# A change to a kernel

A Trainium2 kernel in raw Bass. Each change is traced through the code before it is run; then its result is given, and at the end why.

## The inputs

From the reference program:

~~~python
kernel_name = 'mk_adj_preln_d4_adj_64_9318b7'
~~~

The reference program's inputs, by name, type and shape:

~~~text
x: float32 [4096, 64]
adj: float32 [4096, 4096]
L0_gnn_t: float32 [1]
L1_gnn_W: float32 [2, 128, 64]
L2_gnn_weight: float32 [64, 64]
L2_gnn_bias: float32 [64]
L3_gnn_t: float32 [1]
L3_gnn_B: float32 [64, 64]
L3_gnn_W1: float32 [65, 256]
L3_gnn_b1: float32 [256]
L3_gnn_W2: float32 [256, 64]
L3_gnn_b2: float32 [64]
~~~

## The kernel

This version passes the check below. Parts that the changes do not touch are left out, as marked.

~~~python
from contextlib import ExitStack
import numpy as np
import concourse.bass as bass
from concourse import mybir
ALU = mybir.AluOpType
ACT = mybir.ActivationFunctionType
AX_X = mybir.AxisListType.X
F32 = mybir.dt.float32
F16 = mybir.dt.float16
BF16 = mybir.dt.bfloat16
U16 = mybir.dt.uint16
P = 128
N = 4096
D = 64
NT = N // P
W = 512
NC = N // W
TQ = 2
NQ = NT // TQ
BLK = TQ * W
CH = 4 * D
# ... lines 22 to 24 left out
L0, L1A, L1B, L2, L3 = range(5)
# ... lines 26 to 39 left out
def ch(p, c):
    return NC - 1 - c if p in (L1A, L2) else c
# ... lines 42 to 48 left out
LAND = 6
IN_SLOT = {}
LOADS = {(_p, _c): [] for _p in range(5) for _c in range(NC)}
def assign_slots():
    held = [None] * LAND
    uses = [[] for _ in range(LAND)]
    last = [-1] * LAND
    came = [0] * LAND
    for p in range(5):
        for c in range(NC):
            order = pair_order(p, c)
            here = [(p * NC + c) * PAIRS + i for i in range(PAIRS)]
            for slot in range(LAND):
                if held[slot] and held[slot][0] == ch(p, c):
                    i = order.index(held[slot][1])
                    last[slot] = here[i]
                    uses[slot].append((p, c, i))
                    IN_SLOT[p, c, i] = (slot, came[slot])
            for i, k in enumerate(order):
                if (ch(p, c), 2 * k) in CACHE_SLOT or (p, c, i) in IN_SLOT:
                    continue
                slot = last.index(min(last))
                came[slot] += 1
                LOADS[p, c].append((k, slot, tuple(uses[slot])))
                held[slot], uses[slot], last[slot] = (ch(p, c), k), [(p, c, i)], here[i]
                IN_SLOT[p, c, i] = (slot, came[slot])
assign_slots()
SCALE = 4096.0
NEIGH = 100
BIT = 128.0
L2_UNSCALE = 2.0 ** (127 - NEIGH) / SCALE
COLS = {}
_at = 0
for _name, _n in (("hop0", P), ("hop1", P), ("l2w", P), ("bT", P), ("w1t", 2),
                  ("b1", 2), ("t", 1), ("bias", D), ("ident", P), ("join", D), ("full", 1),
# ... lines 84 to 87 left out
LATE_FROM = COLS["w1"][0]
def sweep_no(p, c, i=NQ - 1):
    return NQ * (NC * SWEEPS.index(p) + c) + i
def nat_no(p, c, i=0):
    return {L0: c, L1A: 8 + c, L1B: 16 + 2 * c + i, L2: 32 + 2 * c + i, L3: 48 + c}[p]
def copied_no(p, c, i=0):
    return {L0: c, L1B: 8 + 2 * c + i}[p]
def tr_no(p, c):
    return {L0: c, L1B: 8 + c, L2: 16 + c}[p]
TOTALS = {L1A: (1, 2, 3, 4, 7, 9, 10, 11, 12, 15), L1B: (0, 5, 6, 8, 13, 14)}
def totals_at(p, c):
    return [b for b in range(NQ) if block_at(p, c, b) in TOTALS.get(p, ())]
def totalled_no(p, c, b):
    first, second = (TQ * len(TOTALS[k]) for k in (L1A, L1B))
    at = TQ * totals_at(p, c).index(b) + TQ
# ... lines 103 to 105 left out
def tanh_no(p, c):
    return {L1A: c, L1B: 8 + c}[p]
def row_no(p, c):
    return {L0: c, L1B: 8 + c, L2: 16 + c, L3: 24 + c}[p]
def rows_in_no(p, c):
    return {L1B: c, L3: 8 + c}[p]
# ... lines 112 to 114 left out
    return PRO_GROUPS + row_no(p, c)
MASKS = 8
LEAD = 6
LAG = 3
COUNTS_FIRST = {8 + _i: (2 * _i, 2 * _i + 1) for _i in range(7)}
COUNTS_FIRST[NQ - 1] = (NQ - 2,)
# ... lines 121 to 131 stand in the diff
def evac_no(c, b):
    on_dve = b in evac_on_dve(c)
    return sum((k in evac_on_dve(i)) == on_dve for i in range(c + 1) for k in range(b if i == c else NQ))
HT_PE = {L0: "turn", L1B: "turn", L2: 7}
HT_ACT = {L0: "turned", L1B: "turned", L2: 7}
ROWS_AT = 12
ROW_STAGES = {"rows": 4, "hidden": 2, "tanh0": 5, "tanh1": 6, "intra": 9}
ROW_STAGES_0 = {"rows": 11, "hidden": 9, "tanh0": 12, "tanh1": 13, "intra": 15}
STAGES_L0 = {0: 0, 1: 2, "part": 4, "stack": 6, 3: 7, 4: 9, "counts": 10, 5: 11, "weights": 12, 6: 13, 7: 15,
             "left": 16, "turn": 17, "turned": 17, "left out": 18, "hop": 19, "hopped": 20}
STAGES_L1A = {1: 2, "added": 4, "tanh": 6, "hop": 8, "hopped": 10}
STAGES_L2 = {0: 2, "join0": 4, "join1": 5, 4: 5, 5: 7, 6: 10, 7: 13, 8: 15}
STAGES_L1B = {1: 3, "added": 5, "tanh": 6, 3: 7, 4: 8, 5: 10, "turn": 12, "turned": 13, 6: 14, 8: 15}
QUICK = {L1A: {0: 0, 1: 1, 3: 1, 4: 1, 5: 1, 6: 2, 7: 5, "turn": 10, "turned": 10, "hop": 11, "hopped": 12, "part": 13,
               "stack": 14},
         L1B: {1: 1, "added": 2, "tanh": 3, "hop": 5, "hopped": 6},
         L2: {"tanh": 0, 4: 0, 5: 2, "turn": 8, "turned": 9, 6: 10, 7: 10, 8: 11,
              "row sums": 12},
         L3: {0: 0, 1: 1, 4: 3, 5: 5, 6: 6, 7: 8, 8: 10}}
def rows_by_sync(p, c):
    return p == L2 and c < NC - 1
ROWS_KEPT = {6: 5, 8: 4, 9: 6, 10: 3, 12: 2, 14: 1}
LEFT_L1A = {"counts": 2, "weights": 3, "left": 5, "left out": 7}
SUM_STAGES = {"sums": 3, "result": 7, "store": 11}
def stages_after(p, c, b, before, before2):
    def at_block(stages, e):
        return [(k, e) for k, at in stages.items() if at == b]
    if p != L0 and c == 0:
        found = at_block({k: at - NQ for k, at in STAGES_L0.items()}, before2) if p == L1A else []
# ... lines 161 to 163 left out
        return found + at_block({"rows": ROWS_AT}, (p, c)) if p == L1B else found
    if p == L3:
        return at_block(SUM_STAGES, before) + at_block(ROW_STAGES, (p, c))
    if p == L1B:
        return at_block(STAGES_L1B, before) + at_block({"rows": ROWS_AT}, (p, c))
    stages = {L0: STAGES_L0, L1A: STAGES_L1A, L2: STAGES_L2}[p]
    found = at_block({k: at - NQ for k, at in stages.items()}, before2) if before2 else []
# ... lines 171 to 187 left out
def gnn_kernel(nc, x_in, adj_in, left_in_d, wts_in, tri_in, out):
    x1_d = nc.dram_tensor("x1_rows", (P, NT * D), F32, kind="Internal").ap()
    x3_d = nc.dram_tensor("x3_rows", (P, NT * D), F32, kind="Internal").ap()
    left_d = nc.dram_tensor("left_weights", (NC, NT, W), U16, kind="Internal").ap()
    hT_d = nc.dram_tensor("rows_transposed", (NC, P, 2 * P), F32, kind="Internal").ap()
    counts_d = nc.dram_tensor("counts", (NC, NT, W), BF16, kind="Internal").ap()
    rows_from = {L1B: x1_d, L3: x3_d}
    rows_to = {L0: x1_d, L2: x3_d, L3: out}
    with ExitStack() as ctx:
# ... lines 197 to 204 left out
        X = [sb(f"X{i}", [P, NT * D], F32) for i in range(2)]
        uS = sb("uS", [P, MASKS * BLK], BF16)
        wS = sb("wS", [P, WRING * BLK], F16)
        wts = sb("wts", [P, LATE_FROM], F32)
        triA = sb("triA", [P, P], BF16)
        later = sb("later", [P, P], BF16)
        lowS = sb("lowS", [NT, 2 * W], U16)
        countS = sb("countS", [2 * NT, W], BF16)
        accS = sb("accS", [P, W], F32)
        rowsT = sb("rowsT", [P, 2 * P], F32)
        natS = sb("natS", [P, CH], F32)
        xin = sb("xin", [P, CH], F32)
        zS = sb("zS", [P, CH], F32)
        tS = sb("tS", [P, CH], F32)
        hS = sb("hS", [P, CH], F32)
        rowsum = sb("rowsum", [P, NT], F32)
# ... lines 221 to 225 left out
        def totals(c):
            return uS[:, :].bitcast(F32)[:, c * W:(c + 1) * W]
        Z = wS[:, :].bitcast(F32)
        loS = later[0:NT, :].bitcast(F16)
        loadjS = lowS[:, :].bitcast(F32)
        partS = rowsT[:, :].bitcast(BF16)
        lomostS = partS[0:NT, :].bitcast(U16)
        loweightS = countS[NT:2 * NT, :].bitcast(U16)
        late_wts = wS[:, :].bitcast(F32)[:, 2 * W:2 * W + NCOLS - LATE_FROM]
        hidS = uS[:, :].bitcast(F32)[:, 0:2 * W]
        sideS = uS[:, :].bitcast(F32)[:, 2 * W:2 * W + 2 * CH]
# ... lines 237 to 240 left out
        x_all = X[1][:, :]
        pro_stats = tri_f[:, 2 * P:2 * P + 4 * NT]
        def pro_stat(k, g, n=1):
            return pro_stats[:, k * NT + g * 8:k * NT + (g + n) * 8]
        def pro_group(t, g, n=1):
            return t[:, g * 8 * D:(g + n) * 8 * D]
# ... lines 247 to 253 stand in the diff
        x_first_in, x_rest_in = sem("x_first_in"), sem("x_rest_in")
        swept = sem("swept")
        totalled, folded = sem("totalled"), sem("folded")
        sums_done, rowsum_ready = sem("sums_done"), sem("rowsum_ready")
        acc_evac = sem("acc_evac")
        nat_done, nat_evac, copy_used = sem("nat_done"), sem("nat_evac"), sem("copy_used")
        tr_done, tr_evac = sem("tr_done"), sem("tr_evac")
# ... lines 261 to 280 left out
        left_rows = sem("left_rows")
# ... lines 282 to 287 left out
        def wt(name, lo=0, hi=None, rows=(0, P)):
            a, b = COLS[name]
            of, at = (wts, 0) if a < LATE_FROM else (late_wts, LATE_FROM)
            return of[rows[0]:rows[1], a + lo - at:(b if hi is None else a + hi) - at]
        part_sums = wt("hop0")
        def tile(x, t):
            return x[:, t * D:(t + 1) * D]
        def chunk(x, c):
            return x[:, c * CH:(c + 1) * CH]
        def halves(c, lo):
            v = X[1][:, c * CH:(c + 1) * CH].bitcast(F16).rearrange("p (t w) -> p t w", w=2 * D)
            return v[:, :, lo:lo + D]
        def tile16(t):
            return X[1][:, t * D:(t + 1) * D].bitcast(F16)
        def block_of(p, c, b):
            what = (ch(p, c), block_at(p, c, b))
# ... lines 304 to 308 left out
        def wait_landed(eng, p, c, b, first=False):
            k, q = ch(p, c), block_at(p, c, b)
# ... lines 311 to 313 left out
            elif p == L0 or first:
                i = cached_pairs(k).index(q // 2)
                eng.wait_ge(cached_in[i], 16 * (cached_before(k, i) + 1))
        def masks(b):
            return uS[:, (b % MASKS) * BLK:(b % MASKS + 1) * BLK]
        def weights(b):
            return wS[:, (b % WRING) * BLK:(b % WRING + 1) * BLK]
        def left_weights(c):
            return lowS[:, (c % 2) * W:(c % 2 + 1) * W]
        def rows_t(j):
# ... lines 324 to 341 stand in the diff
            return col.rearrange("p (t o) -> p t o", o=1).to_broadcast([P, col.shape[1], D])
        def over_tiles(name):
            return wt(name).rearrange("p (o d) -> p o d", o=1).to_broadcast([P, 4, D])
        def weights_out(eng, ops, c, b):
            n = NQ * c + b
            eng.wait_ge(tri_done, n + 1)
            if n >= WRING:
                eng.wait_ge(w_used, n - WRING + 1)
# ... lines 350 to 356 stand in the diff
            else:
                ops.activation(w, of, ACT.Relu).then_inc(w_ready, 1)
        def counts_of(g):
            c, k = g // PAIRS, pair_order(L2, g // PAIRS)[g % PAIRS]
            at = (2 * g) % MASKS * BLK
            return (uS[LAST:P, at:at + 2 * BLK].rearrange("o (t w) -> o t w", w=W),
                    counts_d[ch(L2, c), 4 * k:4 * k + 4, :].rearrange("(o t) w -> o t w", o=1))
        def rows_load(eng, p, c):
            made = {L1B: L0, L3: L2}[p]
            if p == L3 and c:
                eng.wait_ge(side_ready, c)
            elif p == L3 or c:
                eng.wait_ge(copy_used, copied_no(L1B, NC - 1 if p == L3 else c - 1) + 1)
            eng.wait_ge(rows_out, 16 * (rows_out_no(made, ch(made, ch(p, c))) + 1))
            eng.dma_start(xin[:, :], chunk(rows_from[p], ch(p, c))).then_inc(rows_in, 16)
        def rows_store(eng, p, c):
            if p == L0:
                eng.wait_ge(rows_ready, c + 1)
            else:
                eng.wait_ge(nat_evac, nat_no(p, c) + 1)
            eng.dma_start(chunk(rows_to[p], ch(p, c)), zS[:, :]).then_inc(rows_out, 16)
        block = ctx.enter_context(nc.Block())
        @block.sync
        def _(sp):
            sp.dma_start(pro_group(x_all, 0), pro_group(x_in, 0)).then_inc(x_first_in, 16)
            sp.dma_start(pro_group(x_all, 1, PRO_GROUPS - 1), pro_group(x_in, 1, PRO_GROUPS - 1)).then_inc(x_rest_in, 16)
            sp.dma_start(wts[:, :], wts_in[:, 0:LATE_FROM]).then_inc(wts_in_s, 16)
            sp.dma_start(tri_f[:, 0:2 * P], tri_in).then_inc(tri_in_s, 16)
            def counts_for(g):
                sp.wait_ge(folded, 4 * g + 4)
                sp.dma_start(*counts_of(g)).then_inc(counts_in[g % (MASKS // 2)], 16)
            def left_adjacency(c):
                if c:
                    sp.wait_ge(left_made, c)
                sp.dma_start(loadjS, left_in_d[:, c * W:(c + 1) * W]).then_inc(left_adj, 16)
            def left_over(c):
                if c >= 2:
                    sp.wait_ge(weighed, c - 1)
# ... lines 395 to 402 stand in the diff
            def rows_back(c):
                sp.wait_ge(hT_out, 16 * (ch(L2, c) + 1))
                if c < 3:
                    sp.wait_ge(w_used, NQ * NC - WRING + c % 2 + 1)
                else:
                    sp.wait_ge(hidden_done, c - 1)
                sp.dma_start(hidden_rows(c), hT_d[c]).then_inc(hT_in[c % 2], 16)
# ... lines 410 to 421 left out
            def step(p, c, before, before2):
                if p == L1B and c >= NC - 3:
                    if c == NC - 3:
                        sp.wait_ge(counts_out, 16 * NC)
                    counts_for(c - NC + 3)
                if p == L2 and c == 0:
                    sp.wait_ge(left_out, 16 * NC)
# ... lines 429 to 431 left out
                if p == L3 and c == 0:
                    rows_store(sp, L2, NC - 2)
# ... lines 434 to 444 left out
                for j, (k, slot, uses) in enumerate(LOADS[p, c]):
                    load(p, c, k)
                    if p == L1B and c >= 3 and j == 1:
# ... lines 448 to 450 left out
                    if p == L2 and c >= 2 and j == 3:
                        rows_store(sp, L2, c - 2)
# ... lines 453 to 457 left out
                if (p, c) == (L3, 0):
                    sp.wait_ge(w_used, NQ * NC)
                    sp.dma_start(late_wts, wts_in[:, LATE_FROM:NCOLS]).then_inc(late_wts_in, 16)
                    rows_back(1)
                    rows_back(2)
            def rows_of(p, c, k):
                at = (ch(p, c) * PAIRS + k) * P
                return adj_in[at:at + P, :]
            def keep_pair(c, k):
                i = cached_pairs(c).index(k)
                at = CACHE_SLOT[c, 2 * k]
                if at >= late_at:
                    sp.wait_ge(swept, sweep_no(L0, 0) + 1)
                    sp.wait_ge(const_ready, 1)
                if c:
                    sp.wait_ge(cached_in[i], 16 * cached_before(c, i))
                sp.dma_start(cache[:, at * BLK:(at + 2) * BLK], rows_of(L0, c, k)).then_inc(cached_in[i], 16)
            def load(p, c, k):
                slot, uses = {what[0]: what[1:] for what in LOADS[p, c]}[k]
                for pp, pc, i in uses:
                    if pp != L2:
                        sp.wait_ge(swept, sweep_no(pp, pc, 2 * i + 1) + 1)
                    if pp in (L0, L2):
                        sp.wait_ge(u_ready, mask_no(pp, pc, 2 * i + 1) + 1)
                    for b in (2 * i, 2 * i + 1):
                        if b in totals_at(pp, pc):
                            sp.wait_ge(totalled, totalled_no(pp, pc, b))
                sp.dma_start(land[:, slot, :], rows_of(p, c, k)).then_inc(landed[slot], 16)
            sweep_steps(step, lambda before: None)
        @block.gpsimd
        def _(pool):
# ... lines 489 to 492 left out
            def layernorm(p, c):
                m = row_no(p, c)
                pool.wait_ge(rows_centred, m + 1)
                nc.gpsimd.tensor_tensor(hS[:, :], tS[:, :], tS[:, :], ALU.mult).then_inc(rows_squared, 1)
                inverse_root(norm_no(p, c), 4)
                pool.wait_ge(rstd_ready, norm_no(p, c) + 1)
                nc.gpsimd.tensor_tensor(rows4(tS), rows4(tS), spread(rstd[:, 0:4]), ALU.mult).then_inc(rows_scaled, 1)
            def side(c):
                out = sideS[:, (c % 2) * CH:(c % 2 + 1) * CH]
                if c >= 2:
                    pool.wait_ge(nat_evac, nat_no(L3, c - 1))
                pool.wait_ge(nat_evac, nat_no(L2, ch(L2, c), 1) + 1)
                pool.wait_ge(rows_in, (rows_in_no(L3, c) + 1) * 16)
                pool.wait_ge(rowsum_ready, 1)
# ... lines 507 to 509 left out
                nc.gpsimd.tensor_tensor(out, out, xin[:, :], ALU.add).then_inc(side_step, 1)
# ... lines 511 to 513 left out
                nc.gpsimd.tensor_tensor(rows4(out), rows4(out), over_tiles("b2"), ALU.add).then_inc(side_ready, 1)
            def split_rows(c):
                hi, lo = halves(c, 0), halves(c, D)
                pool.wait_ge(nat_evac, nat_no(L1B, c, 1) + 1)
                nc.gpsimd.tensor_copy(hi, rows4(natS)).then_inc(hi_rows, 1)
                pool.wait_ge(hi_rows, c + 1)
                nc.gpsimd.tensor_tensor(lo, rows4(natS), hi, ALU.subtract).then_inc(copy_used, 1)
            def step(p, c, before, before2):
                if before and before[0] in (L0, L1B, L2):
                    if before[0] == L2:
                        rows = rows4(chunk(X[0], ch(*before)))
                        if before[1] == 0:
                            pool.wait_ge(rows_kept, NC - 1)
                        nc.gpsimd.tensor_tensor(rows, rows, over_tiles("bias"), ALU.add).then_inc(biased, 1)
                    layernorm(*before)
                    if before[0] == L1B:
# ... lines 530 to 537 left out
            for g in range(1, PRO_GROUPS):
                z, t = (pro_group(a, g).rearrange("p (t d) -> p t d", d=D) for a in (x_all, pro))
                nc.gpsimd.tensor_tensor(t, z, spread(pro_stat(1, g)), ALU.add).then_inc(centred, 1)
# ... lines 541 to 544 left out
        def _(act):
            def rows_transposed(p, c):
                nc.scalar.activation(rowsT[:, :], tr_of(p, c), ACT.Copy).then_inc(tr_evac, 1)
            def epilogue(at, e):
# ... lines 549 to 551 left out
                if at == {L0: 0, L2: 0, L3: "sums"}.get(p, 1):
                    if p == L2:
                        act.wait_ge(weighed, c + 1)
                    elif p == L3:
# ... lines 556 to 559 left out
                    if nat_no(p, c):
                        act.wait_ge(nat_done, nat_no(p, c))
                    if p == L2:
                        last = nc.scalar.activation(accS[:, :], accA[:, c % 2, :], ACT.Copy, scale=L2_UNSCALE)
                    else:
                        last = nc.scalar.activation(accS[:, :], accA[:, c % 2, :], ACT.Copy)
                    last.then_inc(acc_evac, 1)
                if at == {L2: 2, L3: None}.get(p, 3):
                    if p == L0:
                        act.wait_ge(nat_done, nat_no(p, c, 0) + 1)
                        if copied_no(p, c):
                            act.wait_ge(copy_used, copied_no(p, c))
                        nc.scalar.activation(natS[:, :], nat[:, 0:CH], ACT.Copy).then_inc(nat_evac, 1)
                if at == "tanh":
                    act.wait_ge(nat_evac, nat_no(p, c, 0) + 1)
                    if p == L1B:
# ... lines 576 to 579 left out
                    nc.scalar.activation((rowsT if p == L1A else natS)[:, :], tS[:, :], ACT.Tanh).then_inc(tanh_done, 1)
                if at == "hopped":
                    act.wait_ge(hop_done, hop_no(p, c) + 1)
                    for of, to in ((0, X[1] if p == L0 else X[0]), (1, Z)):
                        nc.scalar.activation(chunk(to, ch(p, c)).rearrange("p (b t d) -> p b t d", b=2, d=D),
                                             hop_out(p, of), ACT.Copy).then_inc(hop_evac, 1)
                if at == HT_ACT.get(p, None):
                    if p == L2 and c:
                        act.wait_ge(hT_out, 16 * c)
                    act.wait_ge(tr_done, tr_no(p, c) + 1)
                    if p == L0:
                        act.wait_ge(left_made, min(c + 1, NC - 1))
                    rows_transposed(p, c)
                if at == 8 and p in (L1B, L2):
# ... lines 594 to 602 stand in the diff
                    if h == 0 and c:
                        act.wait_ge(intra_done, c)
                    nc.scalar.activation(hidS[:, h * W:(h + 1) * W].rearrange("p (i k r) -> p k i r", i=2, k=2),
                                         spare[:, 2 * h:2 * h + 2, 0:W // 2].rearrange("p k (i r) -> p k i r", i=2),
                                         ACT.Tanh,
                                         bias=hbias[:, h:h + 1]).then_inc(hidden_ready, 1)
                if at == ("store" if p == L3 else 7) and p in rows_to and not rows_by_sync(p, c):
                    rows_store(act, p, c)
                if at == "part":
                    act.wait_ge(counted, NQ * (c + 1))
# ... lines 613 to 617 left out
                    nc.scalar.activation(partS[:, :], spare[:, c % 2, :], ACT.Copy).then_inc(parts_out, 1)
                if at == "weights":
                    act.wait_ge(count_ready, c + 1)
                    act.dma_start(counts_d[c], countS[0:NT, :]).then_inc(counts_out, 16)
                    act.wait_ge(stacked, c + 1)
                    nc.scalar.activation(lomostS, countS[0:NT, :], ACT.Relu, bias=wt("full", rows=(0, NT)),
                                         scale=-BIT).then_inc(left_most, 1)
# ... lines 625 to 627 left out
            def keep_rows(k):
                act.wait_ge(copy_used, copied_no(L1B, k) + 1)
                act.wait_ge(swept, sweep_no(L1B, NC - 1, NQ - 1 - 2 * k) + 1)
                nc.scalar.activation(chunk(X[0], k), chunk(Z, k), ACT.Copy).then_inc(rows_kept, 1)
            def main(p, c, b):
                if (p, c) == (L1B, NC - 1) and b in ROWS_KEPT:
# ... lines 634 to 636 left out
                if p == L2 and b not in evac_on_dve(c):
                    weights_out(act, nc.scalar, c, b)
                if p == L2 and b % 2:
                    counts_for((NQ * c + b) // 2 + MASKS // 2)
# ... lines 641 to 644 left out
            def step(p, c, before, before2):
                for k, e in early_stages(p, c, before, before2):
                    epilogue(k, e)
                for b in range(NQ):
# ... lines 649 to 658 left out
            for g in range(1, PRO_GROUPS):
                act.wait_ge(scaled, g)
                nc.scalar.activation(pro_group(X[0], g), pro_group(pro, g), ACT.Relu, scale=float(np.sqrt(D)))\
# ... lines 662 to 664 left out
        def _(dve):
# ... lines 666 to 673 left out
            def centre(z, t, ntile):
                zv, tv = (a.rearrange("p (t d) -> p t d", d=D) for a in (z, t))
                L(nc.vector.tensor_reduce(st[:, 0:ntile], zv, AX_X, ALU.add))
                return nc.vector.scalar_tensor_tensor(out=tv, in0=spread(st[:, 0:ntile]), scalar=-1.0 / D, in1=zv,
                                                      op0=ALU.mult, op1=ALU.add)
            def variance(s0, ntile):
                L(nc.vector.tensor_reduce(st[:, 8:8 + ntile], s0.rearrange("p (t d) -> p t d", d=D), AX_X, ALU.add))
                nc.vector.tensor_scalar(var[:, 0:ntile], st[:, 8:8 + ntile], D * EPS, None, ALU.add)\
                    .then_inc(var_ready, 1)
            def centre_rows(z):
                centre(z, tS[:, :], 4).then_inc(rows_centred, 1)
            def variance_rows(p, c):
                dve.wait_ge(rows_squared, row_no(p, c) + 1)
                variance(hS[:, :], 4)
            def norm_rows(p, c, to):
                dve.wait_ge(rows_scaled, row_no(p, c) + 1)
                nc.vector.tensor_scalar(to, tS[:, :], 0.0, float(np.sqrt(D)), ALU.max, ALU.mult).then_inc(h_ready, 1)
            def epilogue(at, e):
                p, c = e
                def hop_added():
                    if tanh_no(p, c):
# ... lines 695 to 701 stand in the diff
                    return
                k = row_no(p, c)
                def sums_in():
                    dve.wait_ge(nat_evac, nat_no(p, c, 0) + 1)
                def rows_in_sbuf():
# ... lines 707 to 710 left out
                if p == L0:
                    here = chunk(X[0], c)
                    if at == 3:
# ... lines 714 to 716 left out
                        nc.vector.tensor_tensor(tS[:, :], here, natS[:, :], ALU.mult).then_inc(copy_used, 1)
                        dve.wait_ge(copy_used, copied_no(L0, c) + 1)
                        L(nc.vector.tensor_reduce(st[:, 0:4], rows4(tS), AX_X, ALU.add))
                    if at == 4:
                        L(nc.vector.tensor_scalar(st[:, 8:12], st[:, 0:4], -0.01, 1.0, ALU.mult, ALU.add))
                        rows_written()
                        nc.vector.scalar_tensor_tensor(out=tS[:, :], in0=here, scalar=-0.1,
                                                       in1=chunk(x_all, c), op0=ALU.mult, op1=ALU.add).then_inc(rows_used, 1)
                        dve.wait_ge(rows_used, k + 1)
                        nc.vector.tensor_tensor(rows4(zS), rows4(tS), spread(st[:, 8:12]), ALU.add)\
# ... lines 727 to 732 left out
                    if at == 7:
                        norm_rows(p, c, hS[:, :])
                    if at == "counts":
# ... lines 736 to 739 left out
                        nc.vector.tensor_copy(countS[0:NT, :], spare[0:NT, c % 2, :]).then_inc(count_ready, 1)
# ... lines 741 to 747 left out
                elif p in (L1B, L2):
# ... lines 749 to 751 left out
                    if at == "row sums":
                        dve.wait_ge(sums_done, 1)
                        nc.vector.tensor_scalar(rowsum[:, :], sums_p, -1.0, None, ALU.mult).then_inc(rowsum_ready, 1)
                    if at == 3:
                        if p == L1B:
                            z = chunk(Z if c < NC - 1 else X[0], c)
                            rows_in_sbuf()
                            dve.wait_ge(tanh_done, tanh_no(p, c) + 1)
                            if c == NC - 1:
                                dve.wait_ge(swept, sweep_no(L1B, c) + 1)
                            nc.vector.tensor_tensor(z, xin[:, :], natS[:, :], ALU.add).then_inc(copy_used, 1)
                            dve.wait_ge(copy_used, copied_no(p, c, 0) + 1)
                        else:
                            z = zS[:, :]
# ... lines 766 to 772 stand in the diff
                    if at == 4:
                        variance_rows(p, c)
                    if at == 5:
                        norm_rows(p, c, hS[:, :])
                else:
                    side = sideS[:, (c % 2) * CH:(c % 2 + 1) * CH]
                    if at == "result":
                        dve.wait_ge(nat_done, nat_no(p, c) + 1)
                        dve.wait_ge(side_ready, c + 1)
                        rows_written()
                        nc.vector.tensor_tensor(zS[:, :], side, nat[:, 0:CH], ALU.add).then_inc(nat_evac, 1)
            def main(p, c, b):
                if b in totals_at(p, c):
                    wait_landed(dve, p, c, b, first=True)
                    of, total = block_of(p, c, b), totals(ch(p, c))
                    if p == L1A and b == totals_at(p, c)[0]:
                        if c == 0:
                            dve.wait_ge(counted, NQ * NC)
                        nc.vector.tensor_tensor(total, of[:, 0:W], of[:, W:BLK], ALU.add).then_inc(totalled, 1)
                    else:
                        for i in range(TQ):
                            dve.wait_ge(totalled, totalled_no(p, c, b) - TQ + i)
                            nc.vector.tensor_tensor(total, total, of[:, i * W:(i + 1) * W], ALU.add)\
                                .then_inc(totalled, 1)
                if p == L1B and c < NC - 1 and b == NQ - 1:
# ... lines 798 to 806 stand in the diff
                dve.wait_ge(tanh_done, tanh_no(L1A, NC - 1) + 1)
                for h in range(2):
                    at = (2 * c + h) * 8
                    L(nc.vector.transpose(tS[:, :], totals(c)[:, h * CH:(h + 1) * CH]))
                    nc.vector.tensor_reduce(part_sums[:, at:at + 8], tS[:, :].rearrange("p (n k) -> p n k", k=NT), AX_X,
                                            ALU.add).then_inc(folded, 1)
                    dve.wait_ge(folded, 2 * c + h + 1)
            def mask(p, c, b):
                n = NQ * c + b
# ... lines 816 to 818 left out
                elif p == L2:
                    dve.wait_ge(folded, 2 * b + 2)
                rows = P if p == L0 else LAST
                nc.vector.tensor_scalar(masks(b)[0:rows, :], block_of(p, c, b)[0:rows, :], 0.0, None, ALU.not_equal)\
                    .then_inc(u_ready, 1)
            def step(p, c, before, before2):
# ... lines 825 to 836 left out
                for b in range(NQ):
# ... lines 838 to 849 left out
            L(nc.vector.tensor_reduce(pro_stat(0, 1, PRO_GROUPS - 1),
                                      pro_group(x_all, 1, PRO_GROUPS - 1).rearrange("p (t d) -> p t d", d=D), AX_X,
                                      ALU.add))
# ... lines 853 to 857 left out
            nc.vector.tensor_scalar(pro_group(X[0], 0), t, 0.0, float(np.sqrt(D)), ALU.max, ALU.mult).then_inc(x_first, 1)
            for b in range(2):
                mask(L0, 0, b)
            for g in range(1, PRO_GROUPS):
                dve.wait_ge(squared, g)
                L(nc.vector.tensor_reduce(pro_stat(0, g), pro_group(pro_sq, g).rearrange("p (t d) -> p t d", d=D), AX_X,
                                          ALU.add))
                nc.vector.tensor_scalar(pro_stat(2, g), pro_stat(0, g), D * EPS, None, ALU.add).then_inc(var_ready, 1)
# ... lines 866 to 873 left out
            nc.vector.tensor_copy(triA[:, :], tri_f[:, 0:P])
            nc.vector.tensor_copy(later[:, :], tri_f[:, P:2 * P])
            nc.vector.scalar_tensor_tensor(out=hbias[:, :], in0=wt("w1t"), scalar=wt("t"), in1=wt("b1"),
                                           op0=ALU.mult, op1=ALU.add).then_inc(const_ready, 1)
            sweep_steps(step, finish)
        @block.tensor
        def _(pe):
            def nat_free(n):
                if n:
                    pe.wait_ge(nat_evac, n)
# ... lines 884 to 893 stand in the diff
                return [(j, j * P + h * D, slice(h * D, h * D + D)) for j in range(tiles) for h in range(2)]
            def epilogue(at, e):
                p, c = e
                if p == L2 and at in ("join0", "join1") or p == L2 and c == NC - 1 and at == 1:
                    parts = {"join0": (0, 1), "join1": (2, 3)}.get(at, (0, 1, 2, 3))
                    if at != "join1":
                        nat_free(nat_no(p, c, 0))
                        pe.wait_ge(acc_evac, NC * p + c + 1)
                    for j in parts:
                        last = nc.tensor.matmul(nat_of(p, c)[:, j * D:(j + 1) * D], accS[:, j * P:(j + 1) * P], wt("join"),
                                                start=True, stop=True)
                    if at != "join0":
                        last.then_inc(nat_done, 1)
                if p != L2 and at == ("sums" if p == L3 else 1):
                    nat_free(nat_no(p, c, 0))
                    pe.wait_ge(acc_evac, NC * p + c + 1)
                    if p == L1A:
                        for h in range(2):
                            last = nc.tensor.matmul(nat[h * D:(h + 1) * D, 0:CH], wt("join"), accS[:, h * CH:(h + 1) * CH],
# ... lines 913 to 919 stand in the diff
                    tr_free(tr_no(p, c))
                    pe.wait_ge(h_ready, row_no(p, c) + 1)
                    if p == L2:
                        for i in range(2):
# ... lines 924 to 930 stand in the diff
                    if p == L2:
                        for i in range(2):
# ... lines 933 to 939 stand in the diff
                    if p == L0:
                        pe.wait_ge(tr_evac, tr_no(p, c) + 1)
                    else:
                        pe.wait_ge(tanh_done, tanh_no(p, c) + 1)
                    if hop_no(p, c):
                        pe.wait_ge(hop_evac, 2 * hop_no(p, c))
                    w = D if p == L0 else P
                    for t in (0, 2, 1, 3):
                        half = (t // 2 * D, t // 2 * D + D)
                        last = nc.tensor.matmul(spare[:, 2 + t // 2, t % 2 * w:(t % 2 + 1) * w],
                                                rows_t(t % 2)[half[0]:half[1], :],
                                                wt("hop0" if p == L0 else "hop1", 0, w, rows=half), start=True, stop=True)
                    if p == L0:
                        for h in range(2):
                            half = (h * D, (h + 1) * D)
                            last = nc.tensor.matmul(spare[half[0]:half[1], 2, CH:2 * CH], wt("hop0", D, P, rows=half),
                                                    rowsT[half[0]:half[1], :], start=True, stop=True)
                    last.then_inc(hop_done, 1)
                if at == "row sums":
                    pe.wait_ge(folded, 2 * NC)
                    for g in range(4):
                        for k in range(2):
                            last = nc.tensor.matmul(sums_p[g * NT:(g + 1) * NT, :], wt("join", k * NT, (k + 1) * NT),
                                                    part_sums[:, g::4], start=(k == 0), stop=(k == 1))
                    last.then_inc(sums_done, 1)
                if at == "stack":
                    pe.wait_ge(parts_out, c + 1)
                    nc.tensor.matmul(spare[0:NT, c % 2, :], later[:, 3 * NT:4 * NT], partS[:, :],
                                     start=True, stop=True).then_inc(stacked, 1)
                if at == "hidden":
# ... lines 970 to 972 left out
                    else:
                        pe.wait_ge(tr_evac, tr_no(L2, NC - 1) + 1)
                        pe.wait_ge(late_wts_in, 16)
                    of = hidden_rows(c) if c else rowsT
                    for h in range(2):
                        for k in range(2):
                            half = (k * D, (k + 1) * D)
                            last = nc.tensor.matmul(spare[:, 2 * h + k, 0:W // 2], wt("w1", h * P, (h + 1) * P, half),
                                                    of[half[0]:half[1], :], start=True, stop=True)
                    last.then_inc(hidden_done, 1)
                if at == "intra":
                    pe.wait_ge(hidden_ready, 2 * c + 2)
                    for h in range(2):
                        last = nc.tensor.matmul(accA[h * D:(h + 1) * D, c % 2, :], wt("w2", h * D, (h + 1) * D),
                                                hidS[:, h * W:(h + 1) * W], start=False, stop=(c == 0))
                    last.then_inc(intra_done, 1)
            def rows_ready_for(p, part):
# ... lines 990 to 994 left out
                elif p in (L1A, L1B):
                    pe.wait_ge(hop_evac, 2 * hop_no(p - 1, ch(p - 1, part)) + 1)
                else:
                    pe.wait_ge(nat_evac, nat_no(L2, ch(L2, part), 1) + 1)
            def main(p, c, b, before):
                if p == L2:
# ... lines 1001 to 1003 left out
                    elif c:
                        weigh(c - 1, NQ - LAG + b)
# ... lines 1006 to 1010 left out
                of = block_of(p, c, b)
                for k in range(TQ):
                    last = nc.tensor.matmul(accA[k * D:(k + 1) * D, c % 2, :], tile(X[p % 2], TQ * q + k),
                                            of[:, k * W:(k + 1) * W], start=(b == 0), stop=(b == NQ - 1 and (p, c) != (L3, 0)))
                last.then_inc(swept, 1)
                if p == L0 and c == 0:
                    for k in COUNTS_FIRST.get(b, ()):
                        count(c, k)
                elif p == L0:
                    count(c - (b == 0), (b - 1) % NQ)
            def count(c, b):
# ... lines 1022 to 1026 left out
                for k in range(TQ):
                    t = TQ * block_at(L0, c, b) + k
                    last = nc.tensor.matmul(spare[k * D:(k + 1) * D, c % 2, :], later[:, NT - t:NT - t + D],
                                            masks(b)[:, k * W:(k + 1) * W], start=(b == 0), stop=(b == NQ - 1))
                last.then_inc(counted, 1)
            def weights_ready(n):
                c, b = n // NQ, n % NQ
                pe.wait_ge(w_ready_dve if b in evac_on_dve(c) else w_ready, evac_no(c, b) + 1)
            def triangle(c, b):
# ... lines 1036 to 1047 stand in the diff
                n, q = NQ * c + b, block_at(L2, c, b)
# ... lines 1049 to 1054 stand in the diff
                    last = nc.tensor.matmul(accA[:, c % 2, :], tile16(TQ * q + k),
                                            weights(n)[:, k * W:(k + 1) * W].bitcast(BF16),
                                            start=(b == 0 and k == 0), stop=False)
                last.then_inc(w_used, 1)
# ... lines 1059 to 1065 stand in the diff
                for k, e in early_stages(p, c, before, before2):
                    epilogue(k, e)
                s = NC * p + c
                if p == L1A and c == 0:
                    count(NC - 1, NQ - 1)
# ... lines 1071 to 1076 stand in the diff
                    for b in range(NQ - LAG, NQ):
                        weigh(before[1], b)
                if p == L3 and c < 2:
                    pe.wait_ge(nat_evac, nat_no(L2, NC - 2 + c, 1) + 1)
                for b in range(NQ):
                    main(p, c, b, before)
# ... lines 1083 to 1089 left out
def kernel(x, adj, L0_gnn_t, L1_gnn_W, L2_gnn_weight, L2_gnn_bias, L3_gnn_t, L3_gnn_B, L3_gnn_W1,
# ... lines 1091 to 1095 left out
    x_rows = np.ascontiguousarray(host(x).reshape(NT, P, D).transpose(1, 0, 2)).reshape(P, NT * D)
    blocks = np.ascontiguousarray(host(adj).reshape(NC, W, PAIRS, 2 * TQ, P).transpose(0, 2, 4, 3, 1))
    blocks = blocks.reshape(NC * PAIRS * P, PAIR)
    left = np.ascontiguousarray(host(adj)[:, LAST::P].T)
# ... lines 1100 to 1113 left out
    put_diagonal("l2w", host(L2_gnn_weight))
# ... lines 1115 to 1122 left out
    put("ident", np.eye(P, dtype=np.float32))
    eye = np.eye(D, dtype=np.float32)
    put("join", np.concatenate([eye, eye], 0))
# ... lines 1126 to 1129 left out
    tri[:, LAST] = 0.0
    tri[:, P:P + NT] = 1.0
    tri[LAST, P + NT] = 1.0
    tri[:, P + 3 * NT:P + 4 * NT] = np.tile(np.eye(NT, dtype=np.float32), (P // NT, 1))
# ... lines 1134 to 1137 left out
    out = nc.dram_tensor("out_rows", (P, NT * D), F32, kind="ExternalOutput").ap()
# ... lines 1139 to 1141 left out
    return np.ascontiguousarray(got.reshape(P, NT, D).transpose(1, 0, 2)).reshape(N, D)
~~~

## The check

Each version is built for the chip and then run in the instruction-level simulator with its race detector on. The run must end, and the outputs must be finite and agree with the reference within bounds. A version can fail by a data race, a semaphore race, a deadlock, NaN or inf, wrong values, a read of memory that it has not written, or a refusal by the build. The simulator fills memory that was never written with NaN and refuses most reads of bytes that still belong to an earlier tile.

## Change 1, to the kernel above

~~~diff
--- before.py
+++ after.py
@@ -121,11 +121,8 @@
 WRING = 4
 def evac_on_dve(c):
     return (3, 13) if c else ()
-def tri_pair(n):
-    return n % 2 if n < NQ else (n - NQ) % 3
-def tri_before(n):
-    earlier = [k for k in range(max(0, n - 3), n) if tri_pair(k) == tri_pair(n)]
-    return earlier[-1] if earlier else None
+EVAC_STEP = {13: 12}
+TRI_PAIRS = 3
 LAST = P - 1
 def mask_no(p, c, b):
     return (0 if p == L0 else NQ * NC) + NQ * c + b
@@ -247,7 +244,7 @@
         accA = psum("accA", [P, 2, W], F32)
         work = psum("work", [P, 6, W], F32)
         spare, nat, tr = work[:, 0:4, :], work[:, 4, :], work[:, 5, :]
-        sums_p = tr[:, CH:CH + NT]
+        sums_p = accA[:, (NC - 1) % 2, CH:CH + NT]
         landed = [sem(f"landed{i}") for i in range(LAND)]
         cached_in = [sem(f"cached_in{i}") for i in range(MOST_CACHED)]
         wts_in_s, tri_in_s, late_wts_in = sem("wts_in"), sem("tri_in"), sem("late_wts_in")
@@ -324,18 +321,20 @@
             return rowsT[:, j * P:(j + 1) * P]
         def hidden_rows(c):
             return wS[:, (c % 2) * BLK:(c % 2 + 1) * BLK].bitcast(F32)[:, 0:2 * P]
-        def nat_pair(j):
-            return nat[:, 0:CH].rearrange("p (k j d) -> p j k d", k=2, j=2)[:, j]
+        def nat_pair(p, c, j):
+            return nat_of(p, c).rearrange("p (k j d) -> p j k d", k=2, j=2)[:, j]
         def hop_out(p, i):
             if p == L0 and i:
                 return spare[:, 2, CH:2 * CH].rearrange("p (b t d) -> p b t d", b=2, d=D)
             if p == L0:
                 return spare[:, 2:4, 0:P].rearrange("p b (t d) -> p b t d", d=D)
             return spare[:, 2:4, 0:2 * P].rearrange("p b (t y d) -> p y b t d", y=2, d=D)[:, i]
+        def in_place(p, c):
+            return p == L2 or (p, c) == (L1B, NC - 1)
         def nat_of(p, c):
-            return accA[:, c % 2, :] if p == L2 else nat
+            return accA[:, c % 2, 0:CH] if in_place(p, c) else nat[:, 0:CH]
         def tr_of(p, c):
-            return (accA[:, c % 2, CH:2 * CH] if p == L2 else tr[:, 0:CH])
+            return accA[:, c % 2, CH:2 * CH] if in_place(p, c) else tr[:, 0:CH]
         def rows4(t):
             return t[:, 0:CH].rearrange("p (t d) -> p t d", d=D)
         def spread(col):
@@ -350,7 +349,7 @@
             else:
                 eng.wait_ge(nat_evac, nat_no(L1B, 2 * n + 1) + 1)
                 eng.wait_ge(rows_kept, NC - 1)
-            k = tri_pair(n)
+            k = n % TRI_PAIRS
             w, of = weights(n).bitcast(U16), work[:, 2 * k:2 * k + 2, :].rearrange("p a b -> p (a b)")
             if b in evac_on_dve(c):
                 ops.tensor_scalar(w, of, 0.0, None, ALU.max).then_inc(w_ready_dve, 1)
@@ -395,8 +394,7 @@
                 sp.dma_start(left_weights(c), left_d[ch(L2, c)]).then_inc(left_in[c % 2], 16)
             def left_rows_of(c):
                 sp.wait_ge(copy_used, copied_no(L1B, c, 1) + 1)
-                for t in range(4 * c, 4 * c + 4):
-                    sp.dma_start(loS[t:t + 1, :], tile16(t)[LAST:P, :]).then_inc(left_rows, 16)
+                sp.dma_start(loS[4 * c:4 * c + 4, :], chunk(X[1], c)[LAST:P, :].bitcast(F16)).then_inc(left_rows, 16)
             def keep_rows(c):
                 sp.wait_ge(tr_evac, tr_no(L2, c) + 1)
                 sp.dma_start(hT_d[ch(L2, c)], rowsT[:, :]).then_inc(hT_out, 16)
@@ -594,9 +592,9 @@
                     act.wait_ge(nat_done, nat_no(p, c, 1) + 1)
                     if p == L1B:
                         act.wait_ge(copy_used, copied_no(p, c, 1))
-                        nc.scalar.activation(natS[:, :], nat[:, 0:CH], ACT.Copy, scale=SCALE).then_inc(nat_evac, 1)
+                        nc.scalar.activation(natS[:, :], nat_of(p, c), ACT.Copy, scale=SCALE).then_inc(nat_evac, 1)
                     else:
-                        nc.scalar.activation(chunk(X[0], ch(p, c)), nat_of(p, c)[:, 0:CH], ACT.Copy).then_inc(nat_evac, 1)
+                        nc.scalar.activation(chunk(X[0], ch(p, c)), nat_of(p, c), ACT.Copy).then_inc(nat_evac, 1)
                 if p == L3 and at in ("tanh0", "tanh1"):
                     h = int(at[-1])
                     act.wait_ge(hidden_done, c + 1)
@@ -695,7 +693,7 @@
                         dve.wait_ge(tanh_done, tanh_no(p, c))
                     dve.wait_ge(nat_done, nat_no(p, c, 0) + 1)
                     dve.wait_ge(hop_evac, 2 * hop_no(p - 1, ch(p - 1, ch(p, c))) + 2)
-                    nc.vector.tensor_tensor(tS[:, :], chunk(Z, ch(p, c)), nat[:, 0:CH], ALU.add).then_inc(nat_evac, 1)
+                    nc.vector.tensor_tensor(tS[:, :], chunk(Z, ch(p, c)), nat_of(p, c), ALU.add).then_inc(nat_evac, 1)
                 if p == L1A:
                     if at == "added":
                         hop_added()
@@ -766,7 +764,7 @@
                             rows_written()
                             dve.wait_ge(biased, c + 1)
                             dve.wait_ge(nat_done, nat_no(p, c, 0) + 1)
-                            nc.vector.tensor_tensor(z, chunk(X[0], ch(p, c)), nat_of(p, c)[:, 0:CH], ALU.add)\
+                            nc.vector.tensor_tensor(z, chunk(X[0], ch(p, c)), nat_of(p, c), ALU.add)\
                                 .then_inc(nat_evac, 1)
                             dve.wait_ge(nat_evac, nat_no(p, c, 0) + 1)
                         centre_rows(z)
@@ -798,9 +796,13 @@
                     fold_totals(c)
                 if p == L0 and (c or b >= 4):
                     mask(p, c, b)
+                if p == L2:
+                    for k in evac_on_dve(c):
+                        if EVAC_STEP.get(k) == b:
+                            weights_out(dve, nc.vector, c, k)
                 if p == L2 and NQ * c + b + LEAD < NQ * NC:
                     mask(p, (NQ * c + b + LEAD) // NQ, (b + LEAD) % NQ)
-                if p == L2 and b in evac_on_dve(c):
+                if p == L2 and b in evac_on_dve(c) and b not in EVAC_STEP:
                     weights_out(dve, nc.vector, c, b)
             def fold_totals(c):
                 dve.wait_ge(totalled, totalled_no(L1B, c, totals_at(L1B, c)[-1]))
@@ -884,10 +886,10 @@
             def tr_free(n):
                 if n:
                     pe.wait_ge(tr_evac, n)
-            def transposed(of):
+            def transposed(to, of):
                 for j in (0, 2, 1, 3):
                     half = (j // 2) * D
-                    last = nc.tensor.matmul(tr[half:half + D, (j % 2) * P:(j % 2 + 1) * P], of(j), wt("ident"),
+                    last = nc.tensor.matmul(to[half:half + D, (j % 2) * P:(j % 2 + 1) * P], of(j), wt("ident"),
                                             start=True, stop=True)
                 last.then_inc(tr_done, 1)
             def pieces(tiles):
@@ -913,7 +915,7 @@
                                                     start=True, stop=True)
                     else:
                         for j, at, half in pieces(4):
-                            last = nc.tensor.matmul(nat[half, j * D:(j + 1) * D], accS[:, at:at + D], wt("join"),
+                            last = nc.tensor.matmul(nat_of(p, c)[half, j * D:(j + 1) * D], accS[:, at:at + D], wt("join"),
                                                     start=True, stop=True)
                     last.then_inc(nat_done, 1)
                 if at == HT_PE.get(p, None):
@@ -924,7 +926,7 @@
                             last = nc.tensor.transpose(tr_of(p, c)[:, i * P:(i + 1) * P], hS[:, i * P:(i + 1) * P], wt("ident"))
                         last.then_inc(tr_done, 1)
                     else:
-                        transposed(lambda j: tile(hS, j))
+                        transposed(tr_of(p, c), lambda j: tile(hS, j))
                 if at == {L1B: 6, L2: 8}.get(p):
                     nat_free(nat_no(p, c, 1))
                     pe.wait_ge(tr_evac, tr_no(p, c) + 1)
@@ -933,7 +935,7 @@
                             last = nc.tensor.matmul(nat_of(p, c)[:, i * P:(i + 1) * P], rows_t(i), wt("bT"), start=True, stop=True)
                     else:
                         for j, at, half in pieces(2):
-                            last = nc.tensor.matmul(nat_pair(j)[half], rowsT[:, at:at + D], wt("l2w"),
+                            last = nc.tensor.matmul(nat_pair(p, c, j)[half], rowsT[:, at:at + D], wt("l2w"),
                                                     start=True, stop=True)
                     last.then_inc(nat_done, 1)
                 if at == "hop":
@@ -1036,12 +1038,10 @@
                 n, g = NQ * c + b, PAIRS * c + b // 2
                 pe.wait_ge(u_ready, mask_no(L2, c, b) + 1)
                 pe.wait_ge(counts_in[g % (MASKS // 2)], 16 * (g // (MASKS // 2) + 1))
-                if tri_before(n) is not None:
-                    weights_ready(tri_before(n))
-                elif n >= NQ:
-                    pe.wait_ge(rowsum_ready, 1)
+                if n >= TRI_PAIRS:
+                    weights_ready(n - TRI_PAIRS)
                 for k in range(TQ):
-                    last = nc.tensor.matmul(work[:, 2 * tri_pair(n) + k, :], triA[:, :], masks(b)[:, k * W:(k + 1) * W],
+                    last = nc.tensor.matmul(work[:, 2 * (n % TRI_PAIRS) + k, :], triA[:, :], masks(b)[:, k * W:(k + 1) * W],
                                             start=True, stop=True)
                 last.then_inc(tri_done, 1)
             def weigh(c, b):
@@ -1049,6 +1049,9 @@
                 weights_ready(n)
                 if c == 0 and b % 2 == 0:
                     pe.wait_ge(copy_used, copied_no(L1B, q // 2, 1) + 1)
+                if c == 1 and b == 0:
+                    pe.wait_ge(nat_evac, nat_no(L1B, NC - 1, 1) + 1)
+                    pe.wait_ge(rowsum_ready, 1)
                 if c >= 2 and b == 0:
                     pe.wait_ge(nat_evac, nat_no(L2, c - 2, 1) + 1)
                 for k in range(TQ):
@@ -1059,7 +1062,7 @@
                 if b == NQ - 1:
                     pe.wait_ge(left_in[c % 2], 16 * (c // 2 + 1))
                     if c == 0:
-                        pe.wait_ge(left_rows, 16 * NT)
+                        pe.wait_ge(left_rows, 16 * NC)
                     nc.tensor.matmul(accA[:, c % 2, :], loS, left_weights(c).bitcast(BF16),
                                      start=False, stop=True).then_inc(weighed, 1)
             def step(p, c, before, before2):
@@ -1071,6 +1074,8 @@
                 if p == L2 and c == 0:
                     pe.wait_ge(count_ready, NC)
                     pe.wait_ge(hop_evac, 2 * hop_no(L1A, NC - 1) + 2)
+                    pe.wait_ge(tr_evac, tr_no(L1B, NC - 2) + 1)
+                    pe.wait_ge(nat_evac, nat_no(L1B, NC - 2, 1) + 1)
                 if s >= 2:
                     pe.wait_ge(acc_evac, s - 1)
                 if p == L3 and c == 0:
~~~

### Trace

1. The hunks, in the diff's order.
- a. `tri_pair`/`tri_before` go; `EVAC_STEP = {13: 12}` and `TRI_PAIRS = 3` arrive.
- b. `sums_p` moves from `tr` (work bank 5) to `accA[:, 1, CH:CH + NT]`.
- c. `in_place` is added; `nat_of`, `tr_of` and `nat_pair` give accA bank `c % 2` for L2 and for (L1B, 7).
- d. `weights_out` reads pair `n % 3`.
- e. `left_rows_of`: four DMAs become one into `loS[4c:4c+4, :]`.
- f. Two ScalarE copies read `nat_of`.
- g, h. Two VectorE adds read `nat_of`.
- i. VectorE evacuates block 13 at step 12.
- j to m. `transposed` takes a target; TensorE writes go to `nat_of`, `tr_of`, `nat_pair(p, c, j)`.
- n. `triangle` writes pair `n % 3` and loses its `rowsum_ready` wait.
- o. `weigh(1, 0)` gains waits on `nat_evac` and `rowsum_ready`.
- p. The `left_rows` wait becomes `16 * NC`.
- q. The step (L2, 0) gains waits on `tr_evac` and `nat_evac`.

2. Shapes of c. `CH` = 256, so `accA[:, c % 2, 0:CH]` and `nat[:, 0:CH]` are both [128, 256] fp32, and `tr_of` takes columns 256 to 511 of the same bank. Each dropped `[:, 0:CH]` now sits inside `nat_of`. Callers slice at most to column 256, and each matmul output stays within one bank.

3. Pairs (a, d, n). Pair k is work banks 2k and 2k+1: n = 0 uses 0–1, n = 1 uses 2–3, n = 2 uses 4–5, n = 3 uses 0–1 after `weights_ready(0)`, n = 64 uses pair 1 after 61, and n = 127 uses pair 1 after 124. Writer and reader both compute `n % TRI_PAIRS`. New is that n = 2 writes `nat` and `tr` in chunk 0. Are they free? The last users of `nat` and `tr` before L2 are now (L1B, 6), because (L1B, 7) is in place. Hunk q waits for `tr_evac` ≥ 8 + 6 + 1 = 15 and `nat_evac` ≥ 16 + 12 + 1 + 1 = 30, the evacuations of (L1B, 6). These two waits close it.

4. Can those waits be met? `STAGES_L1B` for `before` = (L1B, 6) run in step (L1B, 7), "turned" at block 13 and stage 8 at block 15. Both precede step (L2, 0) on every engine, so no cycle forms here.

5. (L1B, 7) in accA bank 1. The sweep result there is read by the ScalarE copy to `accS`. Stage 1 on TensorE waits `acc_evac` ≥ `NC * p + c + 1` before writing columns 0–255. VectorE reads them in `hop_added` after `nat_done`. "turn" writes columns 256–511 after `h_ready`, which follows the tanh, which waits on that add's `nat_evac`. Stage 6 waits `tr_evac` ≥ 16, so the ScalarE read of the transposed rows is done. ScalarE stage 8 waits `nat_done` ≥ 32. The chain holds by semaphores.

6. `sums_p` (b) shares bank 1 and columns 256–287 with `tr_of(L1B, 7)`. In `QUICK[L2]` the order is "turn" 8, "turned" 9, stage 6 at 10, stage 8 at 11, "row sums" at 12. On TensorE stage 6 has waited `tr_evac` ≥ 16, so the byte overlap with the transposed rows is ordered. Is the ScalarE read of columns 0–255 at stage 8 ordered against the "row sums" matmuls? Those wait only on `folded`; no `nat_evac` ≥ 32 precedes them in the printed lines. The bytes are disjoint, but the Trainium skill, "PSUM — Partial Sum Buffer", states that two engines in one bank and quadrant collide even at different addresses. The VectorE read of `sums_p` beside that ScalarE read has the same exposure. The TensorE lines of `main` for L2 are partly left out. `weigh` waits `copy_used` for chunk `q // 2`, which covers stage 8 only for chunk 7. A bank conflict is possible, depending on the schedule.

7. `weigh(1, 0)` restarts bank 1 with `start=True`. Hunk o waits `nat_evac` ≥ 32 and `rowsum_ready` ≥ 1, so both readers are finished. Their producers are stages 11 and 12 of step (L2, 0), while `weigh(1, 0)` comes `LAG` blocks into step (L2, 1). The removed `rowsum_ready` wait guarded `tr`, which no longer holds the sums.

8. Hunk i. For c ≥ 1, at b = 12 VectorE waits `tri_done` ≥ 16c + 14 before `mask` of n + 6. `triangle(c, 13)` needs its mask, issued with `LEAD` = 6 at b = 7, and the weights of block 10 from ScalarE. `w_used` ≥ n − 3 needs `weigh(c, 9)`, which precedes triangle 13 with `LAG` = 3. Neither needs anything later on VectorE in the printed lines. Block 3 still precedes block 13, so `evac_no` counts agree; at b = 13 the new condition prevents a second evacuation.

9. Counts of e and p. Eight chunks with one DMA each give 8 × 16 = 128 = `16 * NC`, and only the full total is awaited. The `copy_used` wait before the DMA is kept.

10. Operands of e. `later` is [128, 128] bf16, so `loS` is [32, 128] fp16 and the destination `loS[4c:4c+4, :]` is [4, 128]: four partitions of 128 elements. The source `chunk(X[1], c)[LAST:P, :]` is [1, 256] fp32, bitcast to [1, 512] fp16: one partition. The element totals agree at 512, and the order would be right: c = 0 tiles 0–3, c = 7 tiles 28–31, each 128 halves. The shapes do not agree. The old form paired [1, 128] with [1, 128].

11. Does any other DMA pair unlike shapes? `counts_of` pairs one partition with four rows and rearranges both sides, `"o (t w) -> o t w"` and `"(o t) w -> o t w"`, to [1, 4, 512]. `left_adjacency`, `keep_rows` and `rows_load` also pair like with like. The new DMA has no rearrange. To pair them, the source run would have to be cut to [4, 128], with leading steps inside one partition, or the destination given a later dimension that steps partitions. The Trainium skill, "DMA: Bandwidth & Descriptors", states that the SBUF side takes its partition from dim 0 only and that later steps stay within that partition's row. A source cut as [1, 4, 128] against [4, 128] remains conceivable; whether `dma_start` does this, the Trainium skill does not say. The printed operands are mismatched as written.

12. Weighing. Steps 3 to 5 and 7 to 9 close on explicit waits. Two suspicions remain. The [4, 128] against [1, 512] DMA is met while the kernel is built, on every schedule, before any instruction runs. The bank 1 sharing of step 6 is only possible and comes later, in the run. The forecast is a refusal by the build at the merged `left_rows_of` DMA, with the bank conflict ranked second.

Verdict before the run: the build refuses it (chance of passing: 33 in 100).

### Result

The version failed with a data race.

~~~text
PsumBankConflict: PSUM bank conflict (core 0): Activation READ(accA) and the earlier PE WRITE(accA) both use PSUM bank 1, partitions 0-31, and nothing orders them: the earlier instruction is PE instruction #1400 and engine Activation is only synchronized with PE instructions through #1392.
Prior Instruction I-6292 :  PE Matmult out=[dt.float32@accA_set+768:[[1024, 32], [1, 32]]] in=[dt.float32@wts_set:[[774, 128], [4, 32]], dt.float32@wts_set+741:[[774, 128], [1, 32]]] start_tensor_calc=False stop_tensor_calc=True tile_size=(128, 32) tile_position=(0, 0) 
Current Instruction I-1542 : ACT Activation wait:S[copy_used]>=23 out=[dt.float32@natS_set:[[256, 128], [1, 256]]] in=[dt.float32@accA_set+512:[[1024, 128], [1, 256]], 0, 4096, 0] func=ActivationFunctionType.Copy  update:S[nat_evac]++1
~~~

## Trying a fix

Step 6 found this. `accA_set+768` is `sums_p` in bank 1, written by PE #1400; `accA_set+512` is the stage 8 read of (L1B, 7), ordered only through #1392. The "row sums" matmuls must wait for that read's `nat_evac` ≥ 32.

~~~diff
--- before.py
+++ after.py
@@ -960,4 +960,5 @@
                 if at == "row sums":
                     pe.wait_ge(folded, 2 * NC)
+                    pe.wait_ge(nat_evac, nat_no(L1B, NC - 1, 1) + 1)
                     for g in range(4):
                         for k in range(2):
~~~

The ScalarE copy at stage 8 now ends before the first "row sums" matmul, and `sums_done` carries that order to the VectorE read. Stage 8 stands at block 11 and its matmuls at block 10, both before block 12, so a deadlock is unlikely. The count 32 is 16 + 15 + 1. What remains is a later fault the first hid, above all the element order of the merged `left_rows_of` DMA. Chance of passing: 84 in 100.

The patched version passed the check.

The run confirms that no access to bank 1 is left unordered in the simulator and that nothing behind this fault failed; the patched version was not run on a chip. The patch cures the fault: the missing order is now in the program, for VectorE's read too. It gives up the overlap of the ScalarE copy with the "row sums" matmuls and TensorE work queued behind them. That the stages of (L1B, 7) run at the block numbers of `QUICK[L2]` rests on left-out lines; the pass shows that the new wait is met. No run tested the merged `left_rows_of` DMA alone.

## Why change 1 failed

The rule that decides the case comes from the Trainium skill, "PSUM — Partial Sum Buffer": two engines in one bank and quadrant must be kept apart, even at disjoint columns. Before the change the banks did that, with the sums in `tr` (work bank 5) and the copy reading `nat` (bank 4). By that page, a chip is harmed when the two overlap: status 1004, and reads that mostly return wrong data (not run).

The trace in hindsight. Step 6 named the exact gap, "no `nat_evac` ≥ 32 precedes them in the printed lines", then weakened it: "A bank conflict is possible, depending on the schedule." On a chip the collision depends on timing, but the check fails the pair because nothing orders it. The new `nat_evac` ≥ 32 wait in `weigh(1, 0)` comes too late to help.

The forecast went wrong in steps 11 and 12. Step 10 is right that the shapes differ and that the element totals agree. Step 11 left open how `dma_start` pairs [4, 128] with [1, 512], yet called the operands "mismatched as written". Step 12 then ranked a refusal first, as something "met while the kernel is built, on every schedule". The build accepted the DMA, and the patched version passed with it. A guess at the builder was ranked above a missing wait shown in the code. The counts of steps 3 to 9 hold on recount.

To carry over. When a change moves PSUM outputs into spare columns of a bank that another engine reads, list every access to that bank and, for each pair on different engines that shares a 32-partition quadrant, find the semaphore wait, or the chain of waits, that orders it. A pair with no such order is a fault even at disjoint columns, and it ranks above a guessed refusal by the build.
